# A change to a kernel

A Trainium2 kernel in raw Bass. Each change is traced through the code before it is run; then its result is given, and at the end why.

## The inputs

From the reference program:

~~~python
kernel_name = 'mk_seq_postln_d1_jaxref_r4_ca74e2'
~~~

The reference program's inputs, by name, type and shape:

~~~text
L0_attn_x: float32 [32, 512, 256]
L0_attn_Wq: float32 [256, 256]
L0_attn_bq: float32 [256]
L0_attn_Aq: float32 [8, 256]
L0_attn_Bq: float32 [256, 8]
L0_attn_Wk: float32 [256, 256]
L0_attn_bk: float32 [256]
L0_attn_Ak: float32 [8, 256]
L0_attn_Bk: float32 [256, 8]
L0_attn_Wv: float32 [256, 256]
L0_attn_bv: float32 [256]
L0_attn_Av: float32 [8, 256]
L0_attn_Bv: float32 [256, 8]
L0_attn_Wo: float32 [256, 256]
L0_attn_bo: float32 [256]
L0_attn_Ao: float32 [8, 256]
L0_attn_Bo: float32 [256, 8]
L0_ffn_ln_w: float32 [256]
L0_ffn_ln_b: float32 [256]
L0_ffn_Wqkv: float32 [1536, 256]
L0_ffn_Wout_l: float32 [256, 512]
L0_ffn_rt_q: float32 [1, 256]
L0_ffn_rt_kv: float32 [1, 256]
L0_ffn_gamma: float32 [256]
L0_ffn_Wq: float32 [512, 256]
L0_ffn_Wkv: float32 [1024, 256]
L0_ffn_Wout_h: float32 [256, 512]
L0_ffn_null_kv: float32 [2, 8, 64]
L0_ffn_null_q: float32 [256]
~~~

## The kernel

This version passes the check below. Parts that the changes do not touch are left out, as marked.

~~~python
import math
from contextlib import ExitStack
import concourse.bass as bass
from concourse import mybir
F32 = mybir.dt.float32
BF16 = mybir.dt.bfloat16
F32R = mybir.dt.float32r
HI, LO = 0, 1
ALU = mybir.AluOpType
ACT = mybir.ActivationFunctionType
AX = mybir.AxisListType
P = 128
NB = 32
S = 512
E = 256
T = S // P
C = E // P
# ... lines 18 to 25 left out
IN2 = H2 * D2
M2 = IN2 // P
W2H = D2 + 1
WIN = 64
# ... lines 30 to 94 left out
def seq(tensor, n):
    return tensor[n:n + 1, :, :] if isinstance(n, int) else tensor[bass.ds(n, 1), :, :]
def block_kernel(nc, x, xT, wq, wk, wv, wo, aq, ak, av, ao, bq_, bk_, bv_, bo_,
# ... lines 98 to 100 left out
    with ctx:
        def sb(name, shape, dt=F32):
            return ctx.enter_context(nc.sbuf_tensor(name, shape, dt))
        def sem(name):
            return ctx.enter_context(nc.semaphore(name))
        def dram(name, shape, dt=F32):
            return nc.dram_tensor(name, shape, dt, kind="Internal").ap()
        parts_d = dram("parts_d", (2, 2, 3, C * P, S), BF16)
        norm_d = dram("norm_d", (NB, P, T * E))
        light_d = dram("light_d", (NB, P, T * E))
        route_d = dram("route_d", (NB, 2 * T, P))
# ... lines 112 to 115 left out
        w_v = sb("w_v", [P, C, E]); w_o = sb("w_o", [P, C, E])
        b_q = sb("b_q", [P, C]); b_k = sb("b_k", [P, C])
        b_v = sb("b_v", [P, E]); b_o = sb("b_o", [P, E])
        lnw = sb("lnw", [P, C]); lnb = sb("lnb", [P, C]); gam = sb("gam", [P, C])
        rt = sb("rt", [P, 2, E])
# ... lines 121 to 134 stand in the diff
        s_shift_in = [step_sem(f"s_shift_in{g}") for g in range(G1)]
        s_s2 = step_sem("s_s2"); s_p = step_sem("s_p")
        s_pv = step_sem("s_pv"); s_ot = step_sem("s_ot")
# ... lines 138 to 148 stand in the diff
            lora_a = sb1("lora_a", [RANK, 4, E]); lora_b = sb1("lora_b", [RANK, 4, E])
            with nc.Block() as block:
                @block.sync
                def _(sp):
                    for n, (w, wt, a, bT) in enumerate(weights):
                        sp.dma_start(w[:, :, :], wt.rearrange("(c p) e -> p c e", p=P)).then_inc(s_w, 16)
                        sp.dma_start(lora_a[:, n, :], a).then_inc(s_w, 16)
                        sp.dma_start(lora_b[:, n, :], bT).then_inc(s_w, 16)
                    for dst, src in ((b_q, bq_), (b_k, bk_), (lnw, ln_w), (lnb, ln_b), (gam, gamma)):
                        sp.dma_start(dst[:, :], src.rearrange("(c p) -> p c", p=P),
                                     allow_slow_non_contiguous=True).then_inc(s_w, 16)
                    for dst, src in ((b_v, bv_), (b_o, bo_)):
                        sp.dma_start(dst[:, :], src.rearrange("(a e) -> a e", a=1).broadcast_to([P, E])).then_inc(s_w, 16)
                    sp.dma_start(rt[:, 0, :], rt_q.broadcast_to([P, E])).then_inc(s_w, 16)
                    sp.dma_start(rt[:, 1, :], rt_kv.broadcast_to([P, E])).then_inc(s_w, 16)
                @block.gpsimd
                def _(pool):
                    nc.gpsimd.memset(half[:, :], -0.5).then_inc(s_init, 1)
                    nc.gpsimd.memset(ident[:, :], 0.0).then_inc(s_ident, 1)
                    pool.wait_ge(s_ident, 1)
                    nc.gpsimd.affine_select(out=ident[:, :], in_=ident[:, :], compare_op=ALU.not_equal, fill=1.0,
                                            base=0, pattern=[[-1, P]], channel_multiplier=1).then_inc(s_ident, 1)
                @block.tensor
                def _(pe):
                    pe.wait_ge(s_w, 16 * 21)
                    for n in range(4):
                        for c in range(C):
                            nc.tensor.matmul(PS[:, n, c * E:(c + 1) * E], lora_a[:, n, c * P:(c + 1) * P],
                                             lora_b[:, n, :], start=True, stop=True).then_inc(s_lora, 1)
                @block.vector
                def _(dve):
                    for n, (w, _, _, _) in enumerate(weights):
                        dve.wait_ge(s_lora, C * (n + 1))
                        nc.vector.scalar_tensor_tensor(
                            out=w[:, :, :], in0=PS[:, n, :].rearrange("p (c e) -> p c e", c=C), scalar=LORA,
                            in1=w[:, :, :], op0=ALU.mult, op1=ALU.add).then_inc(s_lora_used, 1)
                    dve.wait_ge(s_lora_used, 4)
                    nc.vector.tensor_scalar(b_q[:, :], b_q[:, :], D1 ** -0.5, None, ALU.mult).then_inc(s_ready, 1)
                    dve.wait_ge(s_ready, 1)
        with ExitStack() as c1:
            def sb1(name, shape, dt=F32):
# ... lines 190 to 197 stand in the diff
            nmax = sb1("nmax", [P, H1 * T])
            shift = sb1("shift", [4 * T, 2, SHIFT, P], BF16)
            shift_r = sb1("shift_r", [4 * T, P])
# ... lines 201 to 232 stand in the diff
                @block.vector
                def _(dve):
                    for n in range(2):
                        nc.vector.memset(vx[n][:, :, :, D1:W1], 1.0).then_inc(s_init, 1)
                        nc.vector.memset(ks[n][DEEP:DEEP + SHIFT, :, :], 1.0).then_inc(s_init, 1)
# ... lines 238 to 243 stand in the diff
                    for m in range(16):
                        for k in range(4):
                            for name in tiles_of(m, k, has):
                                at[f, name] = len(tiles)
                                tiles.append(TAKEN_BY[name.split()[0]](name))
                def full(f, name):
                    return at[f, name] + 1
                def taken(f, name):
                    return at_place(at[f, name])
# ... lines 253 to 260 left out
                with nc.Block() as block:
                    @block.sync
                    def _(sp):
                        for f, (p, par, has) in enumerate(phases):
                            loads, nexts, curs, prevs = (before(f, piece) for piece in ("load", "next", "cur", "prev"))
                            def stack(group, to):
                                for n, (dst, which) in enumerate(((qs[to], Q_PARTS), (ks[to], K_PARTS))):
                                    for j, m in enumerate(which):
                                        sp.dma_start(dst[D1 * j:D1 * (j + 1), 4 * group:4 * group + 4, :],
                                                     parts_d[to, n, m, 4 * D1 * group:4 * D1 * (group + 1), :]
                                                     .rearrange("(h d) s -> d h s", d=D1)).then_inc(s_stack[group], 16)
                            def shifts(group, nexts=nexts, par=par):
                                sp.wait_ge(s_shift, 4 * nexts + group + 1)
                                for m in range(SHIFT):
                                    sp.dma_start(qs[1 - par][DEEP + m:DEEP + m + 1, 4 * group:4 * group + 4, :]
# ... lines 276 to 285 stand in the diff
                                stack(3, 1 - par)
                            if "prev" in has:
                                if had(f, "prev"):
                                    sp.wait_ge(*taken(f - 1, "O 7"))
                                sp.dma_start(x_s[:, :, :], seq(x, p - 1).rearrange("a (t p) e -> p (a t) e", p=P)).then_inc(s_x, 16)
                            if "xT" in has:
# ... lines 292 to 324 stand in the diff
                            if "prev" in has:
                                sp.wait_ge(*taken(f, "lz 1"))
                                sp.dma_start(seq(light_d, p - 1).rearrange("a p e -> (a p) e"),
# ... lines 328 to 336 left out
                    def _(pool):
                        chain = [0]
                        def link(ins):
                            chain[0] += 1
                            ins.then_inc(s_pool, 1)
# ... lines 342 to 352 stand in the diff
                                link(pool_pow(sc[:, 1, :], sc[:, 0, :]))
                                pool.sem_inc(s_rstd, 1)
                                link(nc.gpsimd.tensor_tensor(sc[:, 2, :], sc[:, 1, :], sc[:, 1, :], ALU.mult))
                                link(nc.gpsimd.tensor_tensor(sc[:, 3, :], sc[:, 2, :], v, ALU.mult))
                                link(nc.gpsimd.tensor_scalar(sc[:, 4, :], sc[:, 3, :], EPS_LN, None, ALU.add))
                                link(pool_pow(sc[:, 5, :], sc[:, 4, :]))
                                pool.wait_ge(s_x1, T * (prevs + 1))
                                for t in range(T):
# ... lines 361 to 389 stand in the diff
                                    if "cur" in has:
                                        n = 64 * curs + 4 * m + k
                                        act.wait_ge(s_s2, n + 1)
                                        if n >= 8:
                                            act.wait_ge(s_pv, (n - 8) // 4 + 1)
                                        nc.scalar.activation(probs[:, n % 8, :], PS[:, 2 + n % 2, :], ACT.Exp).then_inc(s_p, 1)
                                        if k == 2 and m and m % 4 == 0:
                                            heads_out(m // 4 - 1)
                                    for name in tiles_of(m, k, has):
                                        kind, n = name.split()[0], int((name + " 0").split()[1])
                                        b = bank(f, name)
# ... lines 401 to 406 stand in the diff
                                            continue
                                        if TAKEN_BY[kind](name) != BY_ACT:
                                            continue
                                        act.wait_ge(c_full, full(f, name))
                                        if kind == "aT":
                                            ins = nc.scalar.activation(aT[:, n, :], b, ACT.Copy)
                                        elif kind == "qk":
                                            ins = nc.scalar.activation(qk32[:, n, :], b, ACT.Identity,
                                                                       bias=(b_q, b_k)[n // C][:, n % C:n % C + 1],
                                                                       scale=D1 ** -0.5 if n < C else 1.0)
# ... lines 417 to 426 stand in the diff
                                        elif kind == "lp":
                                            if prevs:
                                                act.wait_ge(s_vodd, 16 * prevs)
                                            ins = nc.scalar.activation(vl[:, n - 2 * M2, :, 0:D2],
# ... lines 431 to 436 stand in the diff
                                        ins.then_inc(c_act, 1)
                            if "cur" in has:
                                heads_out(3)
                    @block.vector
                    def _(dve):
                        chain = [0]
                        def link(ins):
                            chain[0] += 1
                            ins.then_inc(s_dve, 1)
                            dve.wait_ge(s_dve, chain[0])
                        for f, (p, par, has) in enumerate(phases):
                            loads, nexts, curs, prevs = (before(f, piece) for piece in ("load", "next", "cur", "prev"))
                            def parts_of_max(hg, nexts=nexts):
                                n = 68 * nexts + 17 * hg + 16
                                dve.wait_ge(s_s1, n + 1)
                                if hg >= 2:
                                    dve.wait_ge(s_shift_in[hg - 2], 48 * (nexts + 1))
                                elif nexts:
                                    dve.wait_ge(s_shift_in[hg + 2], 48 * nexts)
                                rows = PS[0:4 * T, n % 2, 0:P]
                                link(nc.vector.tensor_copy(shift[:, hg % 2, 0, :], rows))
                                nc.vector.tensor_tensor(shift_r[:, :], rows, shift[:, hg % 2, 0, :], ALU.subtract).then_inc(s_max, 1)
                                dve.wait_ge(s_max, n + 1)
                                link(nc.vector.tensor_copy(shift[:, hg % 2, 1, :], shift_r[:, :]))
                                nc.vector.tensor_tensor(shift[:, hg % 2, 2, :], shift_r[:, :], shift[:, hg % 2, 1, :],
                                                        ALU.subtract).then_inc(s_shift, 1)
                            for m in range(16):
                                for k in range(4):
# ... lines 465 to 471 left out
                                    for name in tiles_of(m, k, has):
                                        kind, n = name.split()[0], int((name + " 0").split()[1])
                                        b = bank(f, name)
                                        if kind == "S":
                                            h, j = n // 2, 2 * (n % 2)
                                            dve.wait_ge(c_full, full(f, name))
                                            nc.vector.reduce_max(nml[:, h, j:j + 2],
# ... lines 479 to 490 stand in the diff
                                                an[:, n, :].rearrange("p (h d) -> p h d", d=D1), o[:, :, 0:D1],
                                                rec[:, n, :].rearrange("p (h a) -> p h a", a=1).broadcast_to([P, H1, D1]), ALU.mult)
# ... lines 493 to 498 stand in the diff
                                                                          x_s[:, 2 * n:2 * n + 2, :], ALU.add)
                                        elif kind == "v":
                                            ins = nc.vector.tensor_tensor(
# ... lines 502 to 505 left out
                                        elif kind == "lp" and n < 2 * M2:
                                            ins = nc.vector.tensor_scalar(qkl[:, n, :], b, D2 ** -0.5 if n < M2 else 1.0, None, ALU.mult)
                                        elif kind == "lp":
                                            if prevs:
                                                dve.wait_ge(s_vodd, 16 * prevs)
# ... lines 511 to 526 stand in the diff
                                    if "prev" in has and (m, k) == (2, 0):
                                        dve.wait_ge(*taken(f, "y 1"))
                                        for t in range(T):
                                            ins = nc.vector.bn_stats(stats[:, t, :], y[:, t, :])
                                        link(ins)
                                        for t in range(T):
                                            ins = nc.vector.bn_aggr(mv[:, t, :], stats[:, t, :])
                                        ins.then_inc(s_var, 1)
# ... lines 535 to 542 stand in the diff
                                    if "prev" in has and (m, k) == (2, 3):
                                        dve.wait_ge(s_x1, T * (prevs + 1))
                                        for r in range(2):
# ... lines 546 to 553 left out
                    def _(pe):
                        for f, (p, par, has) in enumerate(phases):
                            loads, nexts, curs, prevs = (before(f, piece) for piece in ("load", "next", "cur", "prev"))
# ... lines 557 to 561 left out
                            def values(m, f=f, par=par, curs=curs):
                                hg, t = m // 4, m % 4
                                pe.wait_ge(s_p, 64 * curs + 4 * m + 4)
                                if t == 0 and (curs or hg):
                                    pe.wait_ge(s_ot, 4 * curs + hg)
# ... lines 567 to 572 left out
                            def tile(name, f=f, par=par, curs=curs, prevs=prevs):
# ... lines 574 to 586 left out
                                elif kind == "y":
                                    pe.wait_ge(*taken(f, "aT 1"))
# ... lines 589 to 604 left out
                                elif kind == "rt":
                                    pe.wait_ge(s_rt, prevs + 1)
                                    ins = nc.tensor.transpose(b[0:2 * T, 0:P], rs[:, :, :].rearrange("p r t -> p (r t)"), ident[:, :])
                                elif kind == "xl":
                                    pe.wait_ge(s_xn, 2 * T * prevs + T)
# ... lines 610 to 624 stand in the diff
                                        pe.wait_ge(*taken(f, "lp 10"))
                                        pe.wait_ge(*taken(f, "lp 11"))
                                    r, m = D2 * (h % 2), h // 2
                                    q, k = qkl[r:r + D2, m, :], qkl[r:r + D2, M2 + m, :]
# ... lines 629 to 637 left out
                                elif kind == "T":
                                    pe.wait_ge(*taken(f, f"S {n}"))
# ... lines 640 to 643 left out
                                elif kind == "O":
                                    pe.wait_ge(*taken(f, f"T {2 * n}"))
                                    pe.wait_ge(*taken(f, f"T {2 * n + 1}"))
                                    if n == 0:
                                        pe.wait_ge(s_vodd, 16 * (prevs + 1))
# ... lines 649 to 715 left out
        with ExitStack() as c2:
# ... lines 717 to 726 left out
            with nc.Block() as block:
                @block.sync
                def _(sp):
                    for r in range(2):
                        sp.dma_start(s_r[r * NB:(r + 1) * NB, :],
                                     route_d[:, r * T:(r + 1) * T, :].rearrange("b t s -> b (t s)")).then_inc(r_in, 16)
                    sp.wait_ge(r_slot, 1)
                    sp.dma_start(slot_d, slot[:, :]).then_inc(r_end, 16)
                    sp.wait_ge(r_end, 16)
                @block.scalar
                def _(act):
                    nc.scalar.preload_act_table_set("natural_log_exp_and_others")
                    with act.Fori(0, ITERS - 1) as i:
                        act.wait_ge(r_t, i * 2 + 2)
                        nc.scalar.activation(e_r[:, :], low[:, :], ACT.Exp, bias=nm[:, 0:1], accum_out=se[:, 0:1]).then_inc(r_e, 1)
                        act.wait_ge(r_e, i + 1)
                        nc.scalar.activation(ln[:, :], se[:, :], ACT.Ln).then_inc(r_l, 1)
                    act.wait_ge(r_key, 1)
                    nc.scalar.activation(score[:, :], low[:, :], ACT.Exp).then_inc(r_score, 1)
                @block.vector
                def _(dve):
                    n_dve = [0]
                    def link(ins):
                        n_dve[0] += 1
                        ins.then_inc(r_dve, 1)
                        dve.wait_ge(r_dve, n_dve[0])
# ... lines 753 to 800 left out
                def _(pe):
                    pe.wait_ge(r_slot, 2)
                    for n, src in enumerate((slot[:, :], work[:, 0, :])):
                        for t in range(T):
                            nc.tensor.transpose(PS[:, n, t * R:(t + 1) * R], src[:, t * P:(t + 1) * P],
                                                ident[0:R, 0:R]).then_inc(r_T, 1)
        with ExitStack() as c3:
# ... lines 808 to 844 left out
            with nc.Block() as block:
                @block.sync
                def _(sp):
                    for dst, src in zip([whq] + w_in, (h_q, h_k, h_v, h_out_w)):
                        sp.dma_start(dst[:, :, :], src.rearrange("(c p) e -> p c e", p=P)).then_inc(h_w, 16)
                    sp.dma_start(null_col[:, :, 0:1], null_k.rearrange("(m h) (d a) -> (h d) m a", h=2, a=1),
                                 allow_slow_non_contiguous=True).then_inc(h_w, 16)
                    sp.dma_start(nv_b[:, :, 0:D2], null_v.rearrange("(a h) d -> a h d", a=1).broadcast_to([P, H2, D2])).then_inc(h_w, 16)
                    sp.dma_start(nq_b[:, :], null_q.rearrange("(a e) -> a e", a=1).broadcast_to([P, E])).then_inc(h_w, 16)
                    sp.wait_ge(h_w, 16 * 7)
                @block.scalar
                def _(act):
                    act.wait_ge(h_w, 16 * 7)
                    act.wait_ge(h_zero, 1)
                    for src, dst in zip(w_in, (whk, whv, who)):
                        nc.scalar.activation(dst[:, HI, :, :], src[:, :, :], ACT.Copy).then_inc(h_whi, 1)
                    for par in range(2):
                        nc.scalar.activation(kh[:, par, HI, :, NKV:NKV + 2], null_col[:, :, :], ACT.Copy).then_inc(h_whi, 1)
                @block.vector
                def _(dve):
                    nc.vector.memset(null_col[:, :, 1:2], 0.0).then_inc(h_zero, 1)
                    dve.wait_ge(h_zero, 1)
                    dve.wait_ge(h_w, 16 * 7)
                    for n, (src, dst) in enumerate(zip(w_in, (whk, whv, who))):
                        dve.wait_ge(h_whi, n + 1)
                        nc.vector.tensor_tensor(dst[:, LO, :, :], src[:, :, :], dst[:, HI, :, :], ALU.subtract)
                    for par in range(2):
                        dve.wait_ge(h_whi, 4 + par)
                        nc.vector.tensor_tensor(kh[:, par, LO, :, NKV:NKV + 2], null_col[:, :, :],
                                                kh[:, par, HI, :, NKV:NKV + 2], ALU.subtract)
                @block.gpsimd
                def _(pool):
                    nc.gpsimd.iota(iota_r[:, :], [[1, NKV]], base=0, channel_multiplier=0,
                                   allow_small_or_imprecise_dtypes=True).then_inc(h_init, 1)
                    nc.gpsimd.iota(iota_c[:, :], [[1, 1]], base=0, channel_multiplier=1,
                                   allow_small_or_imprecise_dtypes=True).then_inc(h_init, 1)
                    nc.gpsimd.memset(vh[:, :, :, :, D2:W2H], 1.0).then_inc(h_init, 1)
                    nc.gpsimd.memset(nv_b[:, :, D2:W2H], 1.0).then_inc(h_init, 1)
            def run_heavy(phases):
# ... lines 884 to 889 left out
                def full(f, kind, n):
                    return at[f, kind, n] + 1
                def at_place(n):
                    return (h_act, h_dve)[tiles[n]], sum(t == tiles[n] for t in tiles[:n + 1])
                def taken(f, kind, n=0):
                    return at_place(at[f, kind, n])
                def bank(f, kind, n):
                    return PS[:, at[f, kind, n] % 8, :]
                def before(f, piece, par=None):
                    return sum(piece in has and par in (None, q) for _, q, has in phases[:f])
                def had(f, piece):
                    return f > 0 and piece in phases[f - 1][2]
# ... lines 902 to 911 stand in the diff
                    @block.sync
                    def _(sp):
                        for f, (p, par, has) in enumerate(phases):
                            if "onehot" in has:
                                if before(f - 1, "onehot") and f > 1:
                                    sp.wait_ge(h_split, before(f - 1, "onehot"))
                                sp.dma_start(norm[:, par, :, :].rearrange("p t e -> p (t e)"),
                                             batch(norm_d, p + 2)).then_inc(h_norm[par], 16)
                            if "heads" in has:
# ... lines 921 to 923 left out
                                sp.dma_start(row[:, par, :], this.broadcast_to([P, S])).then_inc(h_row[par], 16)
# ... lines 925 to 938 left out
                    def _(pool):
# ... lines 940 to 966 left out
                    def _(act):
# ... lines 968 to 1007 left out
                    def _(dve):
                        chain = [0]
                        def link(ins):
                            chain[0] += 1
                            ins.then_inc(h_link, 1)
                            dve.wait_ge(h_link, chain[0])
# ... lines 1014 to 1108 left out
                    def _(pe):
# ... lines 1110 to 1226 left out
~~~

## The check

Each version is built for the chip and then run in the instruction-level simulator with its race detector on. The run must end, and the outputs must be finite and agree with the reference within bounds. A version can fail by a data race, a semaphore race, a deadlock, NaN or inf, wrong values, a read of memory that it has not written, or a refusal by the build. The simulator fills memory that was never written with NaN and refuses most reads of bytes that still belong to an earlier tile. The race detector takes semaphore waits and drains, with what follows from them, as order. Queue order serves between TensorE's matmuls and transposes, except in the row-tile case below; on another engine it does not order a compute instruction's write after an earlier compute instruction's read, whatever the distance. It also counts as data races, when nothing orders them, two engines on one PSUM bank and 32-partition quadrant, reads included; two matmuls from different row tiles of one tiling mode into one bank and quadrant; and two Pool instructions in which different Q7 cores both read or both write the same 16 partitions, the cores being counted from each operand's start partition. A wait on an engine's compute instruction covers its earlier compute instructions. Most reads of SBUF or PSUM bytes last written under another tensor's name are refused, padding included.

## Change 1, to the kernel above

~~~diff
--- before.py
+++ after.py
@@ -121,14 +121,14 @@
         half = sb("half", [P, 4 * T])
         weights = [(w_q, wq, aq, vec_q), (w_k, wk, ak, vec_k), (w_v, wv, av, vec_v), (w_o, wo, ao, vec_o)]
         s_w = sem("s_w"); s_init = sem("s_init"); s_ident = sem("s_ident")
-        s_lora = sem("s_lora"); s_lora_used = sem("s_lora_used"); s_ready = sem("s_ready")
+        s_lora = sem("s_lora"); s_lora_used = sem("s_lora_used"); s_ready = sem("s_ready"); s_wl = sem("s_wl")
         step_sems = []
         def step_sem(name):
             step_sems.append(sem(name))
             return step_sems[-1]
         s_xT = step_sem("s_xT"); s_x = step_sem("s_x"); s_xb = step_sem("s_xb")
         s_split = step_sem("s_split")
-        s_parts = [step_sem("s_q_parts"), step_sem("s_k_parts")]
+        s_parts = [step_sem("s_parts0"), step_sem("s_parts1")]
         s_stack = [step_sem(f"s_stack{g}") for g in range(G1)]
         s_s1 = step_sem("s_s1"); s_max = step_sem("s_max")
         s_shift = step_sem("s_shift")
@@ -138,11 +138,16 @@
         c_full = step_sem("c_full")
         c_act = step_sem("c_act"); c_dve = step_sem("c_dve")
         s_var = step_sem("s_var"); s_rstd = step_sem("s_rstd"); s_x1 = step_sem("s_x1"); s_xn = step_sem("s_xn")
+        s_xhi = step_sem("s_xhi"); s_xlo = step_sem("s_xlo")
         s_rt = step_sem("s_rt"); s_lmax = step_sem("s_lmax"); s_vodd = step_sem("s_vodd")
         s_norm_out = step_sem("s_norm_out"); s_route_out = step_sem("s_route_out"); s_z_out = step_sem("s_z_out")
         s_pool = step_sem("s_pool"); s_dve = step_sem("s_dve")
         def pool_pow(out_ap, in_ap):
             return nc.gpsimd.tensor_tensor(out_ap, in_ap, half[:, 0:in_ap.shape[-1]], ALU.pow)
+        def product(out_, a, b, start, stop):
+            nc.tensor.matmul(out_, a(LO), b(HI), start=start, stop=False)
+            nc.tensor.matmul(out_, a(HI), b(LO), start=False, stop=False)
+            return nc.tensor.matmul(out_, a(HI), b(HI), start=False, stop=stop)
         with ExitStack() as c1:
             def sb1(name, shape, dt=F32):
                 return c1.enter_context(nc.sbuf_tensor(name, shape, dt))
@@ -190,8 +195,6 @@
                 return c1.enter_context(nc.sbuf_tensor(name, shape, dt))
             xT_s = [sb1(f"xT_s{n}", [P, C, S]) for n in range(2)]
             qk32 = sb1("qk32", [P, 2 * C, S])
-            rest = sb1("rest", [P, C, S])
-            parts = sb1("parts", [P, 3, C, S], BF16)
             qs = [sb1(f"qs{n}", [DEEP + SHIFT, H1, S], BF16) for n in range(2)]
             ks = [sb1(f"ks{n}", [DEEP + SHIFT, H1, S], BF16) for n in range(2)]
             vx = [sb1(f"vx{n}", [P, T, H1, W1]) for n in range(2)]
@@ -201,32 +204,40 @@
             probs = sb1("probs", [P, 8, S])
             oT = sb1("oT", [P, G1, S])
             rec = sb1("rec", [P, T, H1])
-            an = sb1("an", [P, T, E])
-            aT = sb1("aT", [P, C, S])
-            y = sb1("y", [P, T, E])
             stats = sb1("stats", [P, T, 6]); mv = sb1("mv", [P, T, 2])
             sc = sb1("sc", [P, 8, T])
             x1 = sb1("x1", [P, T, E])
             xn = sb1("xn", [P, T, E])
-            rs = sb1("rs", [P, 2, T]); rsT = sb1("rsT", [2 * T, P])
-            wl = sb1("wl", [P, C, 3 * IN2]); wlo = sb1("wlo", [P, M2, E])
+            rs = sb1("rs", [P, 2, T])
+            wl = sb1("wl", [P, 2, C, 3 * IN2], F32R); wlo = sb1("wlo", [P, M2, E])
             qkl = sb1("qkl", [P, 2 * M2, S])
+            xlT = sb1("xlT", [P, 2, C, S], F32R)
+            pl = sb1("pl", [P, T, 3 * WIN])
             vl = sb1("vl", [P, T, H2, W2H]); vodd = sb1("vodd", [WIN, T, H2, W2H])
             nml = sb1("nml", [P, H2, T])
             recl = sb1("recl", [P, H2, T])
             al = qk32
             alT = qkl[:, 0:M2, :]
             x_s = xn
-            xlT = aT
-            z = y
-            pl = y[:, :, :].rearrange("p t e -> p (t e)")[:, 0:T * 3 * WIN].rearrange("p (t c) -> p t c", t=T)
+            an = qkl[:, M2:M2 + 2, :].rearrange("p m (a e) -> p (m a) e", e=E)
+            xl32 = oT[:, 2:4, :]
+            rsT = oT[0:2 * T, 1, 0:P]
+            rms = xn
+            wl_in = probs[:, 0:6, :].rearrange("p n s -> p (n s)").rearrange("p (c e) -> p c e", c=C)
+            y = x1; z = x1
+            parts = pl[:, :, :].rearrange("p t c -> p (t c)").bitcast(BF16).rearrange("p (m s) -> p m s", m=3)
+            aT = qkl[:, 0:C, :]
             pTl = xn
             junk = qkl[:, 0:M2, :].rearrange("p m (a e) -> p (m a) e", e=E)
             with nc.Block() as block:
+                @block.scalar
+                def _(act):
+                    act.wait_ge(s_w, 16 * 25)
+                    nc.scalar.activation(wl[:, HI, :, :], wl_in, ACT.Copy).then_inc(s_wl, 1)
                 @block.sync
                 def _(sp):
-                    sp.dma_start(wl[:, :, 0:2 * IN2], l_qk.rearrange("(c p) e -> p c e", p=P)).then_inc(s_w, 16)
-                    sp.dma_start(wl[:, :, 2 * IN2:], l_v.rearrange("(c p) e -> p c e", p=P)).then_inc(s_w, 16)
+                    sp.dma_start(wl_in[:, :, 0:2 * IN2], l_qk.rearrange("(c p) e -> p c e", p=P)).then_inc(s_w, 16)
+                    sp.dma_start(wl_in[:, :, 2 * IN2:], l_v.rearrange("(c p) e -> p c e", p=P)).then_inc(s_w, 16)
                     sp.dma_start(wlo[:, :, :], l_out.rearrange("(c p) e -> p c e", p=P)).then_inc(s_w, 16)
                     sp.dma_start(xT_s[0][:, :, :], xT[0, :, :].rearrange("(c p) s -> p c s", p=P)).then_inc(s_w, 16)
                     sp.wait_ge(s_w, 16 * 25)
@@ -238,6 +249,8 @@
                     nc.vector.memset(vl[:, :, :, D2:W2H], 1.0).then_inc(s_init, 1)
                     nc.vector.memset(PS[:, PV_BANK, :], 0.0).then_inc(s_init, 1)
                     dve.wait_ge(s_init, 7)
+                    dve.wait_ge(s_wl, 1)
+                    nc.vector.tensor_tensor(wl[:, LO, :, :], wl_in, wl[:, HI, :, :], ALU.subtract)
             def run(phases):
                 tiles, at = [], {}
                 for f, (_, _, has) in enumerate(phases):
@@ -276,10 +289,10 @@
                                                  .rearrange("a h (t s) -> a (h t) s", t=T),
                                                  shift[:, group % 2, m, :]).then_inc(s_shift_in[group], 16)
                             def write_parts(n, loads=loads, par=par):
-                                sp.wait_ge(s_split, 2 * loads + n + 1)
+                                sp.wait_ge(s_split, 4 * loads + n + 1)
                                 for m in range(3):
-                                    sp.dma_start(parts_d[par, n, m, :, :].rearrange("(c p) s -> p c s", p=P),
-                                                 parts[:, m, :, :]).then_inc(s_parts[n], 16)
+                                    sp.dma_start(parts_d[par, n // C, m, (n % C) * P:(n % C + 1) * P, :],
+                                                 parts[:, m, :]).then_inc(s_parts[n % 2], 16)
                             if "next" in has:
                                 if had(f, "cur"):
                                     sp.wait_ge(s_s2, 64 * curs)
@@ -292,33 +305,37 @@
                                 if "next" in has:
                                     sp.wait_ge(c_full, full(f, "v 1"))
                                 sp.dma_start(xT_s[1 - par][:, :, :], seq(xT, p + 3).rearrange("a (c p) s -> p (a c) s", p=P)).then_inc(s_xT, 16)
+                            if "load" in has:
+                                write_parts(0)
                             if "prev" in has:
                                 sp.wait_ge(*taken(f, "rt"))
-                                sp.dma_start(seq(route_d, p - 1).rearrange("a r s -> (a r) s"), rsT[:, :]).then_inc(s_route_out, 16)
+                                sp.dma_start(seq(route_d, p - 1).rearrange("a r s -> (a r) s"), rsT).then_inc(s_route_out, 16)
                             if "next" in has:
                                 shifts(0)
                             if "load" in has:
-                                write_parts(0)
+                                write_parts(1)
+                            if "prev" in has:
+                                sp.wait_ge(s_xn, 2 * T * (prevs + 1))
+                                sp.dma_start(seq(norm_d, p - 1).rearrange("a p e -> (a p) e"),
+                                             rms[:, :, :].rearrange("p t e -> p (t e)")).then_inc(s_norm_out, 16)
+                            if "load" in has:
+                                write_parts(2)
                             if "prev" in has:
                                 for name in ("lp 10", "lp 11"):
                                     sp.wait_ge(*taken(f, name))
                                 sp.dma_start(vodd[:, :, :, :], vl[WIN:P, :, :, :]).then_inc(s_vodd, 16)
                             if "load" in has:
-                                write_parts(1)
+                                write_parts(3)
                             if "next" in has:
                                 shifts(1)
                             for group in range(3):
                                 if "load" in has:
                                     if group == 0:
-                                        sp.wait_ge(s_parts[0], 48 * (loads + 1))
-                                        sp.wait_ge(s_parts[1], 48 * (loads + 1))
+                                        sp.wait_ge(s_parts[0], 96 * (loads + 1))
+                                        sp.wait_ge(s_parts[1], 96 * (loads + 1))
                                     if "cur" in has:
                                         sp.wait_ge(s_s2, 64 * curs + 16 * (group + 1))
                                     stack(group, par)
-                                if group == 0 and "prev" in has:
-                                    sp.wait_ge(s_xn, 2 * T * (prevs + 1))
-                                    sp.dma_start(seq(norm_d, p - 1).rearrange("a p e -> (a p) e"),
-                                                 an[:, :, :].rearrange("p t e -> p (t e)")).then_inc(s_norm_out, 16)
                             if "next" in has:
                                 shifts(2)
                                 shifts(3)
@@ -342,11 +359,25 @@
                             pool.wait_ge(s_pool, chain[0])
                         for f, (p, par, has) in enumerate(phases):
                             loads, nexts, curs, prevs = (before(f, piece) for piece in ("load", "next", "cur", "prev"))
+                            def split(n, f=f, loads=loads, has=has):
+                                if "load" not in has:
+                                    return
+                                pool.wait_ge(*taken(f, f"qk {n}"))
+                                chunks = 4 * loads + n
+                                if chunks:
+                                    pool.wait_ge(s_parts[(chunks - 1) % 2], 48 * ((chunks + 1) // 2))
+                                q = qk32[:, n, :]
+                                link(nc.gpsimd.tensor_copy(parts[:, 0, :], q))
+                                link(nc.gpsimd.tensor_tensor(q, q, parts[:, 0, :], ALU.subtract))
+                                link(nc.gpsimd.tensor_copy(parts[:, 1, :], q))
+                                nc.gpsimd.tensor_tensor(parts[:, 2, :], q, parts[:, 1, :], ALU.subtract).then_inc(s_split, 1)
                             if "prev" in has:
                                 pool.wait_ge(s_x, 16 * (prevs + 1))
                                 nc.gpsimd.tensor_tensor(x_s[:, :, :], x_s[:, :, :],
                                                         b_o[:, :].rearrange("p (a e) -> p a e", a=1).broadcast_to([P, T, E]),
                                                         ALU.add).then_inc(s_xb, 1)
+                            split(0)
+                            if "prev" in has:
                                 pool.wait_ge(s_var, prevs + 1)
                                 v = mv[:, :, 1]
                                 link(nc.gpsimd.tensor_scalar(sc[:, 0, :], v, EPS_LN, None, ALU.add))
@@ -361,29 +392,24 @@
                                     nc.gpsimd.tensor_scalar(xn[:, t, :], x1[:, t, :], sc[:, 5, t:t + 1], None, ALU.mult).then_inc(s_xn, 1)
                                 link(nc.gpsimd.tensor_scalar(sc[:, 6, :], sc[:, 3, :], 1e-24 / E, None, ALU.max))
                                 link(pool_pow(sc[:, 7, :], sc[:, 6, :]))
-                            if "load" in has:
-                                for n in range(2):
-                                    pool.wait_ge(*taken(f, f"qk {2 * n + 1}"))
-                                    if loads or n:
-                                        pool.wait_ge(s_parts[1 - n], 48 * (loads + n))
-                                    q = qk32[:, C * n:C * n + C, :]
-                                    r = rest[:, :, :]
-                                    link(nc.gpsimd.tensor_copy(parts[:, 0, :, :], q))
-                                    link(nc.gpsimd.tensor_tensor(r, q, parts[:, 0, :, :], ALU.subtract))
-                                    link(nc.gpsimd.tensor_copy(parts[:, 1, :, :], r))
-                                    nc.gpsimd.tensor_tensor(parts[:, 2, :, :], r, parts[:, 1, :, :],
-                                                            ALU.subtract).then_inc(s_split, 1)
+                            split(1)
                             if "prev" in has:
+                                pool.wait_ge(s_xn, 2 * T * prevs + T)
+                                pool.wait_ge(c_full, full(f, "xl 1"))
                                 for t in range(T):
-                                    nc.gpsimd.tensor_scalar(an[:, t, :], x1[:, t, :], sc[:, 7, t:t + 1], None, ALU.mult).then_inc(s_xn, 1)
+                                    nc.gpsimd.tensor_scalar(rms[:, t, :], x1[:, t, :], sc[:, 7, t:t + 1], None, ALU.mult).then_inc(s_xn, 1)
+                            split(2)
+                            split(3)
                     @block.scalar
                     def _(act):
                         for f, (p, par, has) in enumerate(phases):
                             loads, nexts, curs, prevs = (before(f, piece) for piece in ("load", "next", "cur", "prev"))
-                            def heads_out(hg, f=f, has=has, curs=curs):
+                            def heads_out(hg, f=f, has=has, curs=curs, prevs=prevs):
                                 act.wait_ge(s_pv, 16 * curs + 4 * hg + 4)
                                 if hg == 0 and "prev" in has:
                                     act.wait_ge(c_full, full(f, "tok 3"))
+                                if hg == 1 and "prev" in has:
+                                    act.wait_ge(s_route_out, 16 * (prevs + 1))
                                 nc.scalar.activation(oT[:, hg, :], PS[:, PV_BANK, :], ACT.Copy).then_inc(s_ot, 1)
                             for m in range(16):
                                 for k in range(4):
@@ -401,6 +427,9 @@
                                         if kind == "S":
                                             h, j = n // 2, 2 * (n % 2)
                                             act.wait_ge(s_lmax, 16 * prevs + n + 1)
+                                            if n == 0 and "load" in has:
+                                                act.wait_ge(s_parts[0], 96 * (loads + 1))
+                                                act.wait_ge(s_parts[1], 96 * (loads + 1))
                                             nc.scalar.activation(pl[:, j, :], b[:, 0:3 * WIN], ACT.Exp, bias=nml[:, h, j:j + 1])
                                             nc.scalar.activation(pl[:, j + 1, :], b[:, 256:256 + 3 * WIN], ACT.Exp,
                                                                  bias=nml[:, h, j + 1:j + 2]).then_inc(c_act, 1)
@@ -417,10 +446,13 @@
                                         elif kind == "rt":
                                             if prevs:
                                                 act.wait_ge(s_route_out, 16 * prevs)
-                                            ins = nc.scalar.activation(rsT[:, :], b[0:2 * T, 0:P], ACT.Copy)
+                                            ins = nc.scalar.activation(rsT, b[0:2 * T, 0:P], ACT.Copy)
                                         elif kind == "xl":
-                                            ins = nc.scalar.activation(xlT[:, n, :], b, ACT.Identity,
-                                                                       bias=lnb[:, n:n + 1], scale=lnw[:, n:n + 1])
+                                            nc.scalar.activation(xl32[:, n, :], b, ACT.Identity,
+                                                                 bias=lnb[:, n:n + 1], scale=lnw[:, n:n + 1]).then_inc(c_act, 1)
+                                            act.wait_ge(*taken(f, name))
+                                            nc.scalar.activation(xlT[:, HI, n, :], xl32[:, n, :], ACT.Copy).then_inc(s_xhi, 1)
+                                            continue
                                         elif kind == "lp" and n < 2 * M2:
                                             ins = nc.scalar.activation(qkl[:, n, :], b, ACT.Copy,
                                                                        scale=D2 ** -0.5 if n < M2 else 1.0)
@@ -431,6 +463,8 @@
                                                                        b.rearrange("p (h d) -> p h d", d=D2), ACT.Copy)
                                         elif kind == "T":
                                             j = 2 * (n % 2)
+                                            if n == 0:
+                                                act.wait_ge(s_norm_out, 16 * (prevs + 1))
                                             ins = nc.scalar.activation(pTl[:, j:j + 2, :].rearrange("p j c -> p (j c)"), b, ACT.Copy)
                                         elif kind == "lo":
                                             ins = nc.scalar.activation(alT[:, n, :], b, ACT.Copy)
@@ -479,12 +513,14 @@
                                                                  b.rearrange("p (j c) -> p j c", j=2)[:, :, 0:3 * WIN],
                                                                  AX.X, negate=True).then_inc(s_lmax, 1)
                                             continue
+                                        if kind == "xl":
+                                            dve.wait_ge(s_xhi, 2 * prevs + n + 1)
+                                            nc.vector.tensor_tensor(xlT[:, LO, n, :], xl32[:, n, :], xlT[:, HI, n, :],
+                                                                    ALU.subtract).then_inc(s_xlo, 1)
                                         if TAKEN_BY[kind](name) != BY_DVE:
                                             continue
                                         dve.wait_ge(c_full, full(f, name))
                                         if kind == "tok":
-                                            if n == 0 and prevs:
-                                                dve.wait_ge(s_norm_out, 16 * prevs)
                                             o = b.rearrange("p (h d) -> p h d", d=W1H)
                                             link(nc.vector.reciprocal(rec[:, n, :], o[:, :, D1]))
                                             ins = nc.vector.tensor_tensor(
@@ -493,6 +529,8 @@
                                         elif kind == "y":
                                             if n == 0:
                                                 dve.wait_ge(s_xb, prevs + 1)
+                                                if prevs:
+                                                    dve.wait_ge(s_xn, 2 * T * prevs)
                                                 if prevs:
                                                     dve.wait_ge(s_z_out, 16 * prevs)
                                             ins = nc.vector.tensor_tensor(y[:, 2 * n:2 * n + 2, :], b.rearrange("p (t e) -> p t e", e=E),
@@ -511,16 +549,19 @@
                                             ins = nc.vector.tensor_copy(vl[:, n - 2 * M2, :, 0:D2], b.rearrange("p (h d) -> p h d", d=D2))
                                         elif kind == "T":
                                             j = 2 * (n % 2)
+                                            if n == 1:
+                                                dve.wait_ge(s_norm_out, 16 * (prevs + 1))
                                             ins = nc.vector.tensor_copy(pTl[:, j:j + 2, :].rearrange("p j c -> p (j c)"), b)
                                         elif kind == "O":
                                             if n == 0 and "load" in has:
-                                                dve.wait_ge(s_split, 2 * loads + 2)
+                                                dve.wait_ge(s_split, 4 * loads + 4)
                                             o = b[:, 0:T * W2H].rearrange("p (t d) -> p t d", d=W2H)
                                             link(nc.vector.reciprocal(recl[:, n, :], o[:, :, D2]))
                                             ins = nc.vector.tensor_tensor(
                                                 al[:, :, n * D2:(n + 1) * D2], o[:, :, 0:D2],
                                                 recl[:, n, :].rearrange("p (t a) -> p t a", a=1).broadcast_to([P, T, D2]), ALU.mult)
                                         elif kind == "lz":
+                                            dve.wait_ge(s_xn, 2 * T * (prevs + 1))
                                             ins = nc.vector.tensor_tensor(z[:, 2 * n:2 * n + 2, :], b.rearrange("p (t e) -> p t e", e=E),
                                                                           x1[:, 2 * n:2 * n + 2, :], ALU.add)
                                         ins.then_inc(c_dve, 1)
@@ -535,8 +576,6 @@
                                     if "prev" in has and (m, k) == (2, 2):
                                         dve.wait_ge(s_rstd, prevs + 1)
                                         dve.wait_ge(s_var, prevs + 1)
-                                        if prevs:
-                                            dve.wait_ge(s_xn, 2 * T * prevs)
                                         for t in range(T):
                                             nc.vector.tensor_scalar(x1[:, t, :], y[:, t, :], mv[:, t, 0:1], sc[:, 1, t:t + 1],
                                                                     ALU.subtract, ALU.mult).then_inc(s_x1, 1)
@@ -610,15 +649,15 @@
                                     for t in range(T):
                                         ins = nc.tensor.transpose(b[:, t * P:(t + 1) * P], xn[:, t, n * P:(n + 1) * P], ident[:, :])
                                 elif kind == "lp" and n < 2 * M2:
-                                    pe.wait_ge(*taken(f, "xl 1"))
+                                    pe.wait_ge(s_xlo, 2 * (prevs + 1))
                                     for c in range(C):
-                                        ins = nc.tensor.matmul(b, wl[:, c, n * P:(n + 1) * P], xlT[:, c, :],
-                                                               start=c == 0, stop=c == C - 1)
+                                        ins = product(b, lambda part: wl[:, part, c, n * P:(n + 1) * P],
+                                                      lambda part: xlT[:, part, c, :], c == 0, c == C - 1)
                                 elif kind == "lp":
                                     t = n - 2 * M2
                                     for c in range(C):
-                                        ins = nc.tensor.matmul(b, xlT[:, c, t * P:(t + 1) * P], wl[:, c, 2 * IN2:],
-                                                               start=c == 0, stop=c == C - 1)
+                                        ins = product(b, lambda part: xlT[:, part, c, t * P:(t + 1) * P],
+                                                      lambda part: wl[:, part, c, 2 * IN2:], c == 0, c == C - 1)
                                 elif kind == "S":
                                     h, half_ = n // 2, n % 2
                                     if n == 0:
@@ -902,10 +941,6 @@
                 def high(f, kind, n):
                     order = [key for key in at if key[1] in HEAVY_SPLIT]
                     return order.index((f, kind, n)) + 1
-                def product(out_, a, b, start, stop):
-                    nc.tensor.matmul(out_, a(LO), b(HI), start=start, stop=False)
-                    nc.tensor.matmul(out_, a(HI), b(LO), start=False, stop=False)
-                    return nc.tensor.matmul(out_, a(HI), b(HI), start=False, stop=stop)
                 def batch(tensor, n):
                     return seq(tensor, n).rearrange("a p e -> (a p) e")
                 with nc.Block() as block:
~~~

### Trace

1. Diff, in order.
- Semaphores: `s_wl`, `s_xhi`, `s_xlo` are new and `s_parts` is renamed. `product` moves up to the outer scope.
- Buffers: `rest`, `parts`, `an`, `aT`, `y`, `rsT` are dropped. `wl` becomes a two-part F32R tensor; `xlT` (F32R) and `pl` are new.
- Views: `an`, `aT` on `qkl`; `xl32`, `rsT` on `oT`; `rms` on `xn`; `wl_in` on `probs`; `y`, `z` on `x1`; `parts` on `pl`.
- Setup: ACT copies HI, DVE subtracts for LO.
- SP: four chunks of `write_parts`, and `norm_out` moves earlier.
- Pool: `split(n)` is spread over the phase, in place in `qk32`; `rms` is written to `xn`.
- ACT: waits in `heads_out(1)`, `S 0`, `T 0`; `xl` has two stages.
- DVE: `xl` LO, and waits in `y`, `T 1`, `O 0`, `lz`.
- PE: `lp` goes through `product`.

2. Shapes. `lp 10` and `lp 11` are the last value tiles, so 2*M2+3 = 11, M2 = 4, IN2 = 512. `wl_in` needs C*3*IN2 = 2*1536 = 3072 elements, and `probs[:, 0:6, :]` has 6*512 = 3072. `parts` needs 3*512 bf16 = 3072 bytes; `pl` has 4*192*4 = 3072. `an` is two rows of 512, that is 4 x 256. All fit.

3. Space. Removed: 4096+6144+4096+4096+4096+512 = 23040 bytes. Added: 12288 (second half of `wl`) + 8192 + 3072 = 23552. Growth is 512. With 16 heads, D1 = 16 and W1 = 17 (inferred), the visible phase tensors come to about 199.5 KB: `qs`/`ks` 65536, `wl` 24576, `probs` 16384, `qkl` 16384, `vl`/`vodd` 16640, `vx` 8704 and the rest. The outer ones are about 12.9 KB, so the sum is about 212400 bytes. The Trainium skill's SBUF page gives about 208 KiB usable, 212992. That is tight but under; small padding and the left-out lines keep some doubt.

4. Setup. Are the `probs` bytes ready when ACT reads them? `s_w` gets 21 increments in the earlier block and 4 here, and `act.wait_ge(s_w, 16 * 25)` takes all of them. DVE waits `s_wl` before `wl[:, LO]`, so both the DMA data and HI precede it. The LO write carries no increment; the block end must order it before `run`, as for the LO writes that end the later heavy setup block.

5. `split` counters. First load: chunk 0 has no wait. Chunk 1 waits `s_parts[0]` >= 48*(2//2) = 48, chunk 2 waits `s_parts[1]` >= 48*(3//2) = 48, chunk 3 waits `s_parts[0]` >= 48*(4//2) = 96. The next load's chunk 0 is chunks = 4: `s_parts[1]` >= 48*(5//2) = 96. SP uses `s_parts[n % 2]` with three DMAs of 16, so each wait equals the full total then issued. No partial count can satisfy it. Final values are 96 per load, matching `96 * (loads + 1)`. `parts_d[par, n // C, m, (n % C) * P:...]` covers the same rows as before.

6. `pl` shared with `parts`. Can Pool write `parts` while PE still reads `pl` from the previous phase? `split(0)` waits `taken(f, "qk 0")`, which follows a PE tile later than all T of the previous phase; the tensor engine page of the skill has matmuls completing in program order. Can ACT exp overwrite unsent parts? `S 0` waits both `s_parts` at 96*(loads+1). Closed both ways.

7. `qk32` in place. The third piece is q - p0 - p1, as before. `al` overwrites after `dve.wait_ge(s_split, 4 * loads + 4)`. The next phase's `qk` write depends on the same chain through `s_parts` and the stacks as the old final split did.

8. `xn`: `x_s`, `xn`, `rms`, `pTl`. Pool writes `xn` after `s_x1`, hence after the `y` read. `rms` waits `c_full` of `xl 1`, so the PE transposes have read `xn`. T writes wait `s_norm_out` on ACT at n = 0 and on DVE at n = 1; this assumes T alternates between the two engines, and `TAKEN_BY` is left out. The next `x_s` load waits `O 7`, after PE has read `pTl`.

9. `x1` = `y` = `z`. `y` waits `s_xn` at 2*T*prevs and `s_z_out`, covering Pool and SP readers. The in-place x1 write waits `s_var`, covering the DVE statistics. `lz` waits `s_xn` at 2*T*(prevs+1), so Pool has made `rms` before z replaces x1. The `link` waits at O come after DVE's own x1 reads.

10. `oT` views. `rsT` and `xl32` are written after PE tiles that follow `tok 3`, so the old heads are read. `heads_out(1)` waits `s_route_out` for `rsT`. `heads_out(2)` at m = 12 overwrites `xl32[0]`; is the DVE LO read over? PE `lp` waits `s_xlo`, and the PV results that ACT waits for by `s_pv` come later on PE, provided lp precedes m = 12. The lp 11 to S to T to O chain with 8 O tiles before the phase end makes that placement needed.

11. `xlT`. ACT writes `xl32` with `c_act`, waits for that count, copies HI with `s_xhi`; DVE waits `s_xhi` and writes LO with `s_xlo`; PE waits `s_xlo` at 2*(prevs+1). HI reaches PE through DVE. Counts per phase are 2 each. Both `product` operands are F32R, with start only on the first and stop on the last of six matmuls.

12. `qkl` views. `tok` writes `an` (rows 4, 5) and ACT writes `aT` (rows 0, 1) after PE has finished the previous phase's S and lz reads. `junk` follows `y 1`, so `aT` has been read. lp overwrites after PE passed `aT` and `y`.

13. Deadlock. SP order is x, xT, parts 0, route, shifts 0, parts 1, norm, parts 2, vodd, parts 3. ACT `S 0` needs parts 3, which needs lp 11 taken (PE already demands that at S 0), qk 3 taken, and shifts 0, which DVE makes near slot 17 (m = 4). x1 appears at (2, 2), then xl and twelve lp tiles, so S begins later than that. `heads_out(1)` at m = 8 needs the route only, after `v 1` and `qk 0`. DVE `rstd` now waits behind `split(0)`, so `qk 0` must be taken before DVE can pass (2, 2). `tiles_of` is left out, so these positions cannot be confirmed; no cycle shows in the printed lines.

14. Forecast. Each alias has a printed wait; what remains is unseen tile order and about half a KiB of space. The riskiest new access is the ACT exp into `pl` over `parts`, closed by `act.wait_ge(s_parts[0], 96 * (loads + 1))` and its partner. A pass is expected, with deadlock the leading alternative.

Verdict before the run: it passes the check (chance of passing: 68 in 100).

### Result

The version passed the check.

## Why change 1 passed

A near version failed with a data race:

~~~text
RaceCondition: Single-core race (core 0)
WRITE(parts_d) without proper synchronization with prior op WRITE(parts_d) that updates s_parts1 to 16, but this WRITE only waited on s_parts1 >= 0. Both are SDMA packets (numbered per (queue, engine) ring, over the whole run, in the order their producers registered them): prior is packets on HWDGE queue of SP (qSPDynamicHW) engines 0,1,2,3,4,5,6,7,8,9,10,11,12,13,14,15 (#29 on engine 0); current is packets on HWDGE queue of SP (qSPDynamicHW) engines 0,1,2,3,4,5,6,7,8,9,10,11,12,13,14,15 (#35 on engine 0): same ring (engine 0), but no packet from #29 up to (not including) #35 carries DMB or WB [cut]
[cut]
~~~

From that version to this one:

~~~diff
--- before.py
+++ after.py
@@ -320,6 +320,5 @@
                                              rms[:, :, :].rearrange("p t e -> p (t e)")).then_inc(s_norm_out, 16)
                             if "load" in has:
-                                write_parts(0)
-                                write_parts(1)
+                                write_parts(2)
                             if "prev" in has:
                                 for name in ("lp 10", "lp 11"):
@@ -327,5 +326,4 @@
                                 sp.dma_start(vodd[:, :, :, :], vl[WIN:P, :, :, :]).then_inc(s_vodd, 16)
                             if "load" in has:
-                                write_parts(2)
                                 write_parts(3)
                             if "next" in has:
~~~

The place most easily broken is the split of the two `parts_d` writes into four chunks. Each `write_parts(n)` sends three DMAs to `parts_d[par, n // C, m, (n % C) * P:(n % C + 1) * P, :]`, so chunks 0 to 3 must each be issued once per load to name distinct DRAM rows. The passing version issues `write_parts(0)`, `write_parts(1)`, `write_parts(2)` and `write_parts(3)` at four separate places.

The near version also had `write_parts(0)` and `write_parts(1)` where this one has `write_parts(2)`. The hunks around the early calls are not part of the difference, so chunks 0 and 1 went out twice. The second `write_parts(1)` writes the same rows of `parts_d` and again increments `s_parts[1]`, with no wait of SP on that semaphore between. The message reports that: a write of `parts_d` against a prior write that updates `s_parts1` to 16, having waited only on `s_parts1 >= 0`. That chunk 1 is the pair is likely, since chunk 1 is the first user of `s_parts1`. The rule is the message's, and the skill's DMA page agrees: two DMA writes of the same bytes on one queue are not ordered without a completion wait between.

On a chip. No chip run of this version is shown, and a pass in the simulator leaves that open.

The trace in hindsight. The forecast was right. Step 5 decided it, "`parts_d[par, n // C, m, (n % C) * P:...]` covers the same rows as before", with step 13 listing parts 0, 1, 2, 3 once each; neither says outright that a repeated chunk would race. Recounted: 3072 elements for `wl_in`, 3072 bytes for `parts`, waits 48, 48, 96, then 96 for the next load, 96 per load at the end, growth 512 bytes. Steps 3, 8, 10 and 13 rested on inferred head sizes, on `TAKEN_BY` or on the tile order in `tiles_of`. The result settles the doubts about space, deadlock and the placement of `lp` before m = 12 for this build and simulator.

To carry over. When one DMA store is split into indexed chunks issued from several places, list every call and check that each index is issued once per round, since a repeated store to the same DRAM rows on one queue needs a completion wait between.
